# A change to a kernel

A Trainium2 kernel in raw Bass. Each change is traced through the code before it is run; then its result is given, and at the end why.

## The inputs

The reference program's inputs, by name, type and shape:

~~~text
L0_attn_x: float32 [2, 1024, 128]
L0_attn_W_qkv_v: float32 [32, 128]
L0_attn_W_qkv_u: float32 [384, 32]
L0_attn_W_o_v: float32 [32, 128]
L0_attn_W_o_u: float32 [128, 32]
L0_ffn_gate_w: float32 [128, 32]
L0_ffn_shared_gate_w: float32 [128, 256]
L0_ffn_shared_up_w: float32 [128, 256]
L0_ffn_shared_down_w: float32 [256, 128]
L0_ffn_routed_gate_w: float32 [32, 128, 256]
L0_ffn_routed_up_w: float32 [32, 128, 256]
L0_ffn_routed_down_w: float32 [32, 256, 128]
~~~

## The kernel

This version passes the check below. Parts that the changes do not touch are left out, as marked.

~~~python
from contextlib import ExitStack
import concourse.bass as bass
from concourse import mybir
F32 = mybir.dt.float32
BF16 = mybir.dt.bfloat16
I32 = mybir.dt.int32
U32 = mybir.dt.uint32
ALU = mybir.AluOpType
ACT = mybir.ActivationFunctionType
AX_X = mybir.AxisListType.X
P = 128
BANK = 512
TILES = 16
QUADS = TILES // 4
TOKENS = TILES * P
EXPERTS = 32
INNER = 256
WROW = 3 * INNER
PAGE = P // 2
TURNS = EXPERTS
SLOTS = 2 * TURNS * PAGE
assert (TOKENS - 1) // PAGE <= TURNS
ROW = P + 4
BLANKS = 4
BATCH_TILES = TILES // 2
# ... lines 26 to 32 left out
SEQ = 1024
GH = 4
GROUPS = 2 * HEADS // GH
UNITS = 2 * GROUPS
CHUNKS = SEQ // P
# ... lines 38 to 40 left out
STEPS = CHUNKS * GH
# ... lines 42 to 48 left out
SCALE = float(HD) ** -0.5
HEAD_OF_STEP = (2, 3, 0, 1)
GROUP_OF = [u // 2 for u in range(UNITS // 2)] + [STACKS + u % STACKS for u in range(UNITS // 2)]
HALF_OF = [u % 2 for u in range(UNITS // 2)] + [u // STACKS for u in range(UNITS // 2)]
# ... lines 53 to 59 stand in the diff
def blocks_beside(u, c):
    at = [MBLOCKS * (u + 1) + AHEAD + 2 * c + i for i in range(2)]
    return [j for j in at if j < MBLOCKS * UNITS]
# ... lines 63 to 68 left out
def bank_users():
    users, core, late = [(("m", 0), SCORE_BANKS[0])], 1, 0
    for u in range(UNITS):
        for c in range(CHUNKS):
# ... lines 73 to 79 left out
            if c == O_CHUNK and u:
                users.append((("o", u - 1), O_LATE if u == UNITS - 1 else SCORE_BANKS[core % 3]))
                core += 1
            if c == M_CHUNK and u + 1 < UNITS:
                users.append((("m", u + 1), M_LATE if u == UNITS - 2 else SCORE_BANKS[core % 3]))
                core += 1
    return users + [(("o", UNITS - 1), SCORE_BANKS[0])]
# ... lines 87 to 104 left out
def build(nc, x_in, w_qkv_v, w_qkv_ut, w_o_v, w_o_ut, gate_w, sh_gate, sh_up, sh_down, r_gate, r_up, r_down, out):
# ... lines 106 to 110 left out
    with ExitStack() as ctx:
# ... lines 112 to 120 left out
        bank = [pair[i // 2][:, i % 2 * BANK:(i % 2 + 1) * BANK] for i in range(4)]
        bank += [ctx.enter_context(nc.psum_tensor(f"bank{i}", [P, BANK], F32))[:, :] for i in range(4, 8)]
        w_exp = sb("w_exp", [P, EXPERTS * WROW])
        w_sh = sb("w_sh", [P, WROW])
        gate_sb = sb("gate_sb", [P, EXPERTS])
# ... lines 126 to 131 left out
        xres = sb("xres", [P, TILES, P])
        xn = sb("xn", [P, TILES, ROW])
        xnT = sb("xnT", [P, TOKENS])
        y_back = xnT[:, :].rearrange("p (t h) -> p t h", h=P)
        identf = sb("identf", [P, P])
        identb = sb("identb", [P, P], BF16)
        before = sb("before", [P, P], BF16)
        onesb = sb("onesb", [P, P], BF16)
# ... lines 140 to 142 left out
        slot_tile = sb("slot_tile", [P, 1])
        zeros = sb("zeros", [P, EXPERTS + 1])
        empty_row = sb("empty_row", [P, ROW])
        stats = sb("stats", [P, TILES, 6])
        mv = sb("mv", [P, TILES, 2])
        var = sb("var", [P, TILES])
        seed = sb("seed", [P, TILES], I32)
        rstd = sb("rstd", [P, TILES])
        newton = sb("newton", [P, TILES])
        shift = sb("shift", [P, TILES])
        top = sb("top", [P, TILES])
# ... lines 154 to 156 left out
        count_i = sb("count_i", [P, EXPERTS], I32)
        spare_to = sb("spare_to", [P, 2 * EXPERTS + 1])
        spare_at = sb("spare_at", [P, EXPERTS])
        first_slot = sb("first_slot", [P, TILES])
        base_e = sb("base_e", [P, EXPERTS])
        full_to = sb("full_to", [P, EXPERTS])
        count_2 = sb("count_2", [P, EXPERTS], I32)
        more_i = sb("more_i", [P, EXPERTS + 1], I32)
        spare_2 = sb("spare_2", [P, EXPERTS])
        base_2 = sb("base_2", [P, EXPERTS])
        below = sb("below", [P, 2 * EXPERTS])
        eid = sb("eid", [P, 1])
        eid_wrap = sb("eid_wrap", [P, 1])
# ... lines 170 to 186 left out
        by_tile = lambda a: a.rearrange("p (t e) -> p t e", e=EXPERTS)
        v_grp = [arena2[:, i] for i in range(2)]
        v_all = sb("v_all", [P, GROUPS, CHUNKS * GH * (HD + 1)])
        v_all5 = v_all[:, :, :].rearrange("p g (c h d) -> p g c h d", c=CHUNKS, h=GH)
# ... lines 191 to 194 left out
        hit = [by_tile(flat2[:, 0:512]), by_tile(late[0][:, 0:512])]
        cand = [by_tile(flat2[:, 512:1024]), by_tile(late[0][:, 512:1024])]
        place = [by_tile(flat2[:, 1024:1536]), by_tile(late[1][:, 0:512])]
        onehot = [flat2[:, 1536:1792].bitcast(BF16), late[1][:, 512:768].bitcast(BF16)]
# ... lines 199 to 214 left out
        rstd_ready = sem("rstd_ready")
        xn_ready = sem("xn_ready")
# ... lines 217 to 220 left out
        logits_ready = sem("logits_ready")
        top_ready = sem("top_ready")
        escore_ready = sem("escore_ready")
        onehot_ready = sem("onehot_ready")
        ranks_ready = sem("ranks_ready")
        eid_ready = sem("eid_ready")
        eid_row = sem("eid_row")
        woff_ready = sem("woff_ready")
        slots_ready = sem("slots_ready")
# ... lines 230 to 269 left out
        pv_done = sem("pv_done")
# ... lines 271 to 277 left out
        stored = sem("stored")
        xn_tile = lambda t: xn[:, t, 0:P]
        quad = lambda g: slice(4 * g, 4 * g + 4)
# ... lines 281 to 291 stand in the diff
        v_bank = lambda i: bank[(2, 3, 6, 7)[i]]
        values_src = lambda i: v_bank(i).rearrange("p (c g h d) -> p g c h d", c=4, g=HEADS // GH, h=GH)
        values_dst = lambda i, g: v_all5[:, i // 2 * GH + g, 4 * (i % 2):4 * (i % 2) + 4, :, 0:HD]
        block = ctx.enter_context(nc.Block())
        @block.sync
        def _(sp):
            for g in range(QUADS):
                sp.dma_start(xres[:, quad(g), :], quad_rows(x_rows, g)).then_inc(x_loaded[g], 16)
            for dst, src in ((gate_sb[:, :], gate_w), (w_sh[:, 0:INNER], sh_gate), (w_sh[:, INNER:2 * INNER], sh_up),
# ... lines 301 to 304 left out
            sp.dma_start(rows_dram[0].rearrange("(p j k) r -> p j (k r)", p=P, k=BLANKS),
                         blank_rows.unsqueeze(1).broadcast_to([P, SLOTS // P // BLANKS, BLANKS * ROW])).then_inc(prefilled[0], 16)
            w3 = w_exp[:, :].rearrange("p (e w) -> p e w", w=WROW)
# ... lines 308 to 313 left out
            def ffn(n):
                sp.wait_ge(scattered, 16 * TILES * (n + 1))
                def clear(j):
                    sp.dma_start(rows_dram[1][bass.ds(j * P, P), :], empty_row[:, :]).then_inc(prefilled[1], 16)
                def load(j, r):
                    at_least(sp, xeT_ps, n * TURNS + j - 3)
                    at_least(sp, ids_done, n * TURNS + j - 3)
                    sp.dma_start(xe[r][:, :], rows_dram[n].rearrange("(s q) r -> s q r", s=2)[:, bass.ds(j * PAGE, PAGE), :]).then_inc(xe_loaded[r], 16)
# ... lines 322 to 333 left out
                for g in range(QUADS):
                    sp.dma_start(y_back[:, quad(g), :], quad_rows(y_dram[n], g)).then_inc(y_loaded[g], 16)
            def attention():
# ... lines 337 to 347 left out
                def load_stacks(g):
                    r = g % STACKS
                    for a in range(2):
                        row = HALF * a
                        for part, n in enumerate(Q_OF_K):
                            rows = slice(row, row + n * HD)
# ... lines 354 to 358 left out
                            sp.dma_start(k_stack[r][rows, :, :].rearrange("p l t -> p (l t)"),
                                         k.unsqueeze(1).broadcast_to([HD, n, 2 * SEQ])).then_inc(stack_loaded[r], 16)
# ... lines 361 to 382 left out
                for u in range(1, UNITS):
                    load_m(u)
                    done = (u - 1) // 2
                    if u % 2 and 1 <= done <= STACKS:
                        sp.wait_ge(pv_done, CHUNKS * 2 * done)
# ... lines 388 to 391 left out
            for g in range(QUADS):
                sp.wait_ge(out_ready, g + 1)
                sp.dma_start(quad_rows(out_rows, g), xres[:, quad(g), :]).then_inc(stored, 16)
            sp.wait_ge(stored, 16 * QUADS)
        @block.gpsimd
        def _(pool):
            own = Tally(pool_own)
# ... lines 399 to 405 left out
            nc.gpsimd.memset(before[:, :], 1.0)
            nc.gpsimd.memset(onesb[:, :], 1.0)
            nc.gpsimd.memset(zeros[:, :], 0.0)
            nc.gpsimd.memset(spare_to[:, 0:1], 0.0)
            nc.gpsimd.iota(xn[:, :, P:ROW].bitcast(I32), pattern=[[BATCH_TILES * P, 2], [1, BATCH_TILES], [0, 4]],
                           base=0, channel_multiplier=BATCH_TILES)
            nc.gpsimd.iota(slot_tile_i[:, :], pattern=[[0, 1]], base=0, channel_multiplier=PAGE)
            w = own.done(nc.gpsimd.iota(iota_i[:, :], pattern=[[-1, EXPERTS]], base=EXPERTS, channel_multiplier=0))
# ... lines 414 to 417 left out
                                    base=0, pattern=[[-1, P]], channel_multiplier=1)
            nc.gpsimd.affine_select(out=before[:, :], in_=before[:, :], compare_op=ALU.is_gt, fill=0.0,
                                    base=0, pattern=[[1, P]], channel_multiplier=-1)
# ... lines 421 to 427 stand in the diff
                        w = own.done(nc.gpsimd.memset(k_stack[i][top:top + HALF // 2, :, :].bitcast(I32), TWO_BF16_ONES))
                        pool.wait_ge(pool_own, w)
                pool.sem_inc(stacks_cleared, 1)
            def ffn(n):
                pool.wait_ge(prefilled[n], 16 * (1, TURNS)[n])
                for t in range(TILES):
                    if t % 4 == 0:
                        pool.wait_ge(slots_ready, n * QUADS + t // 4 + 1)
# ... lines 436 to 441 stand in the diff
                    nc.gpsimd.indirect_dma_start(
                        y_dram[n], bass.IndirectOffsetOnAxis(slot_token[:, r:r + 1].bitcast(U32), 0),
                        yb[r % 4][:, :], None, bounds_check=TOKENS - 1, oob_is_err=False).then_inc(y_stored[r % 4], 16)
# ... lines 445 to 447 left out
            def attention():
                pool.wait_ge(xn_ready, QUADS + 1)
# ... lines 450 to 452 left out
                pool.wait_ge(pool_own, own.done(last))
                def values(u):
                    src = v_all[:, GROUP_OF[u], :].rearrange("p (c h d) -> p c h d", c=CHUNKS, h=GH)
                    nc.gpsimd.tensor_copy(v_grp[u % 2][:, :, :, 0:HD + 1], src).then_inc(vgrp_ready, 1)
                def m_parts(u):
# ... lines 458 to 462 left out
                    pool.wait_ge(pool_own, own.done(nc.gpsimd.tensor_tensor(mpart_of(0), zero, m, ALU.subtract)))
                    pool.wait_ge(pool_own, own.done(nc.gpsimd.tensor_tensor(rest, m, mpart_of(0), ALU.add)))
                    pool.wait_ge(pool_own, own.done(nc.gpsimd.tensor_tensor(mpart_of(1), zero, rest, ALU.subtract)))
                    pool.wait_ge(pool_own, own.done(nc.gpsimd.tensor_tensor(rest, rest, mpart_of(1), ALU.add)))
                    nc.gpsimd.tensor_tensor(mpart_of(2), zero, rest, ALU.subtract).then_inc(mparts_ready, 1)
                def rest(i):
                    pool.wait_ge(part0_sb, i + 1)
                    nc.gpsimd.tensor_tensor(rest_sb[i % 2], rest_sb[i % 2], part_sb[i % 4][:, 0, :],
                                            ALU.subtract).then_inc(rest_pool_ready, 1)
                def part2(i):
                    pool.wait_ge(part1_sb, i + 1)
                    nc.gpsimd.tensor_tensor(part_sb[i % 4][:, 2, :], rest_sb[i % 2], part_sb[i % 4][:, 1, :],
                                            ALU.subtract).then_inc(part2_sb, 1)
# ... lines 476 to 487 left out
                for u in range(1, UNITS):
                    m_parts(u)
# ... lines 490 to 496 stand in the diff
        @block.scalar
        def _(act):
            def xnT_out(use, g, b):
# ... lines 500 to 506 stand in the diff
                        nc.scalar.activation(xn_tile(t), xres[:, t, :], ACT.Identity, scale=rstd[:, t:t + 1],
                                             bias=shift[:, t:t + 1]).then_inc(xn_act_ready, 1)
                    if g > first:
                        xnT_out(use, g - 1, bank[(g - 1) % 2])
            def score_exp(k):
                first, last = TILES_OF[k]
                act.wait_ge(top_ready, k + 1)
                nc.scalar.activation(escore[:, first:last], top[:, first:last], ACT.Exp, scale=-1.0).then_inc(escore_ready, 1)
            def ffn(n):
                def sh_silu(i):
                    act.wait_ge(shg_ps, 8 * n + i + 1)
# ... lines 518 to 531 stand in the diff
                def x_out(j, r):
                    act.wait_ge(xeT_ps, base + j + 1)
                    at_least(act, gu_ps, base + j - 1)
# ... lines 535 to 560 left out
            def attention():
# ... lines 562 to 603 left out
                def yT_out(g):
                    act.wait_ge(yT_ps, g + 1)
                    nc.scalar.activation(xnT[:, g * BANK:(g + 1) * BANK], bank[1], ACT.Copy).then_inc(yT_ready, 1)
                def unit(u):
                    turns_left = UNITS - u
                    for c in range(CHUNKS):
                        for k in range(GH):
                            i = c * GH + k
                            act.wait_ge(score_ps, STEPS * u + i + 1)
                            at_least(act, pv_done, CHUNKS * u + c - 1)
                            nc.scalar.activation(prob[c % 2 * GH + head_of(u, c, k)], ring_bank("score", STEPS * u + i), ACT.Exp,
                                                 scale=SCALE).then_inc(prob_ready, 1)
                            if i == GH and u:
                                sums_out(u - 1)
# ... lines 618 to 624 stand in the diff
                    nc.scalar.activation(oT[:, :], bank[6], ACT.Copy).then_inc(oT_ready, 1)
                m_out(0)
                nc.scalar.activation(escore[:, :], top[:, :], ACT.Exp)
                for i in range(4):
                    act.wait_ge(parts_stored[i], 32 * part_stores(i))
                for u in range(UNITS):
                    unit(u)
                sums_out(UNITS - 1)
                nc.scalar.activation(escore[:, FIRST_TILES:TILES], top[:, FIRST_TILES:TILES], ACT.Silu)
# ... lines 634 to 638 left out
        def _(dve):
            own = Tally(dve_own)
            def after(ins):
                dve.wait_ge(dve_own, own.done(ins))
            def add_projection(g):
                rows = xres[:, quad(g), :]
                dve.wait_ge(proj_ps, g + 1)
                return nc.vector.tensor_tensor(rows, rows, bank[0].rearrange("p (t h) -> p t h", h=P), ALU.add)\
                    .then_inc(proj_added, 1)
            def statistics(first, last):
                for t in range(4 * first, 4 * last):
                    ins = nc.vector.bn_stats(stats[:, t, :], xres[:, t, :])
                after(ins)
                for t in range(4 * first, 4 * last):
                    ins = nc.vector.bn_aggr(mv[:, t, :], stats[:, t, :])
                after(ins)
            def inverse_std(first, last):
                tiles = slice(4 * first, 4 * last)
                v, r, h = var[:, tiles], rstd[:, tiles], newton[:, tiles]
                after(nc.vector.tensor_scalar(v, mv[:, tiles, 1], EPS, None, ALU.add))
                after(nc.vector.tensor_scalar(seed[:, tiles], v.bitcast(I32), 1, None, ALU.logical_shift_right))
                after(nc.vector.tensor_scalar(r.bitcast(I32), seed[:, tiles], -1.0, float(RSQRT_SEED), ALU.mult, ALU.add))
                for _ in range(NEWTON_STEPS):
                    after(nc.vector.scalar_tensor_tensor(out=h, in0=r, scalar=-0.5, in1=r, op0=ALU.mult, op1=ALU.mult))
                    after(nc.vector.tensor_tensor(h, h, v, ALU.mult))
                    after(nc.vector.scalar_tensor_tensor(out=r, in0=h, scalar=1.5, in1=r, op0=ALU.add, op1=ALU.mult))
            def rows(g, n):
                for t in range(4 * g, 4 * g + n):
                    ins = nc.vector.tensor_scalar(xn_tile(t), xres[:, t, :], mv[:, t, 0:1], rstd[:, t:t + 1],
                                                  ALU.subtract, ALU.mult)
                ins.then_inc(xn_ready, 1)
            def normalize(use, first=0, last=QUADS):
                if use:
                    for g in range(first, last):
                        x = xres[:, quad(g), :]
                        dve.wait_ge(y_loaded[g], 16 * ((use + 1) // 2))
                        ins = nc.vector.scalar_tensor_tensor(out=x, in0=y_back[:, quad(g), :], scalar=0.5, in1=x,
                                                             op0=ALU.mult, op1=ALU.add)
                        if use == 3:
                            ins.then_inc(out_ready, 1)
                    if use == 3:
                        return
# ... lines 681 to 687 stand in the diff
                tiles = slice(4 * first, 4 * last)
                nc.vector.scalar_tensor_tensor(out=shift[:, tiles], in0=mv[:, tiles, 0], scalar=-1.0, in1=rstd[:, tiles],
                                               op0=ALU.mult, op1=ALU.mult).then_inc(rstd_ready, 1)
                for g in range(first, last):
                    rows(g, 3)
            def sh_product(n, i):
                dve.wait_ge(shsilu_sb, 8 * n + i + 1)
                at_least(dve, shy_ps, 4 * n + i // 2 - 1)
                nc.vector.tensor_tensor(h_sh[i // 2 % 2][i % 2], sh_bank(n, i % 2, 1), silu_sb[i % 2], ALU.mult).then_inc(shh_sb, 1)
            def sh_add(n, q):
                dve.wait_ge(shy_ps, 4 * n + q + 1)
# ... lines 699 to 714 stand in the diff
                after(nc.vector.tensor_reduce(rtop[:, tiles], cand[n][:, tiles], AX_X, ALU.max))
                nc.vector.tensor_tensor(by_tile(onehot[n])[:, tiles], rev3, wide(rtop), ALU.is_equal).then_inc(onehot_ready, 1)
            def chances(k):
                tiles = slice(*TILES_OF[k])
                dve.wait_ge(escore_ready, k + 1)
                after(nc.vector.tensor_scalar(escore[:, tiles], escore[:, tiles], 1.0, None, ALU.add))
                after(nc.vector.reciprocal(score[:, tiles], escore[:, tiles]))
            def weigh_rows(k):
                first, last = TILES_OF[k]
                x = xn[:, first:last, 0:P]
                after(nc.vector.tensor_tensor(x, x, score[:, first:last].unsqueeze(2).broadcast_to([P, last - first, P]), ALU.mult))
                after(nc.vector.tensor_scalar(first_slot[:, first:last], rtop[:, first:last], float(-PAGE), float(SLOTS),
                                              ALU.mult, ALU.add))
            def spare_pages(k):
                after(nc.vector.tensor_scalar(spare_at[:, :], rev[:, :], float(PAGE), float(-SLOTS - PAGE), ALU.mult, ALU.add))
                dve.wait_ge(ranks_ready, k + 1)
                after(nc.vector.tensor_scalar(count_i[:, :], counts_at[k], -1.0, 0.0, ALU.add, ALU.max))
# ... lines 732 to 746 stand in the diff
                at, more = place[n][:, q], cand[n][:, q]
# ... lines 748 to 754 stand in the diff
                after(nc.vector.tensor_tensor(at, at, by_tile(onehot[n])[:, q], ALU.mult))
# ... lines 756 to 784 stand in the diff
                    add_projection(last)
                    dve.wait_ge(proj_added, QUADS)
                    statistics(last, QUADS)
                    sh_product(1, 1)
                    inverse_std(last, QUADS)
                    tiles = quad(last)
                    nc.vector.scalar_tensor_tensor(out=shift[:, tiles], in0=mv[:, tiles, 0], scalar=-1.0, in1=rstd[:, tiles],
                                                   op0=ALU.mult, op1=ALU.mult).then_inc(rstd_ready, 1)
# ... lines 793 to 803 stand in the diff
                dve.wait_ge(eid_row, n + 1)
                nc.vector.tensor_copy(woff[:, :], eid_row_at[n]).then_inc(woff_ready, 1)
                sh_product(n, 5)
                sh_add(n, 1)
                sh_product(n, 6)
                sh_product(n, 7)
# ... lines 810 to 816 left out
                def product(j, r):
# ... lines 818 to 820 left out
                    nc.vector.tensor_tensor(h_sb[r % 2].rearrange("p (c i) -> p i c", c=2), by_pair(bank[r % 2][:, INNER:2 * INNER]),
                                            by_pair(silu_sb[r % 2][:, 0:INNER]), ALU.mult).then_inc(h_done, 1)
# ... lines 823 to 842 left out
            def attention():
                normalize(1, 0, 2)
                for i in range(4):
                    dve.wait_ge(part0_sb, i + 1)
                    at_least(dve, part2_sb, i - 1)
                    nc.vector.tensor_tensor(rest_sb[i % 2], bank[4 + i % 4][:, :], part_sb[i % 4][:, 0, :],
                                            ALU.subtract).then_inc(rest_ready, 1)
# ... lines 850 to 856 left out
                normalize(1, 2, 4)
                def row_max(j):
# ... lines 859 to 862 left out
                    nc.vector.tensor_reduce(rowmax[u % 2][:, m:m + 1], pair[j % 2][:, :], AX_X, ALU.max).then_inc(smax_read, 1)
                def store_norm(u):
# ... lines 865 to 870 left out
                    nc.vector.tensor_tensor(dst, o[:, :, :, 0:HD], rden[:, :, :].unsqueeze(3).broadcast_to([P, 4, GH, HD]),
                                            ALU.mult).then_inc(o_normed, 1)
                def unit(u):
                    for c in range(CHUNKS):
                        blocks = blocks_beside(u, c)
                        for j in blocks:
                            row_max(j)
                        if c == O_CHUNK and 0 < u < UNITS - 1:
# ... lines 879 to 885 left out
                for u in range(UNITS):
                    unit(u)
                def yT_out(g):
                    dve.wait_ge(yT_ps, g + 1)
                    nc.vector.tensor_copy(xnT[:, g * BANK:(g + 1) * BANK], bank[1]).then_inc(yT_ready, 1)
                def xnT_out(g):
                    dve.wait_ge(xnT_ps, 2 * QUADS + g + 1)
                    nc.vector.tensor_copy(xnT[:, g * BANK:(g + 1) * BANK], bank[1]).then_inc(xnT_ready, 1)
# ... lines 894 to 899 left out
                inverse_std(0, QUADS - 1)
                for g in range(QUADS - 1):
                    rows(g, 4)
# ... lines 903 to 920 stand in the diff
            normalize(3)
        @block.tensor
        def _(pe):
            pe.wait_ge(consts_ready, 2)
            def transpose_rows(use, g, b):
                pe.wait_ge(xn_ready, use * QUADS + g + 1)
                if use < 2:
                    pe.wait_ge(xn_act_ready, use * QUADS + g + 1)
# ... lines 929 to 932 left out
                ins.then_inc(xnT_ps, 1)
            def logits(n, g):
                if n == 0 and g == 0:
# ... lines 936 to 967 stand in the diff
                pe.wait_ge(smax_read, UNITS * MBLOCKS)
                at_least(pe, yT_ready, g)
# ... lines 970 to 974 left out
            def project_out(g):
                pe.wait_ge(yT_ready, g + 1)
                at_least(pe, proj_added, g)
                if g == QUADS - 1:
                    pe.wait_ge(slots_ready, 2 * QUADS - 1)
                for t in range(4):
                    at = (4 * g + t) * P
                    ins = nc.tensor.matmul(bank[0][:, t * P:(t + 1) * P], xnT[:, at:at + P], w_out[:, :], start=True, stop=True)
                ins.then_inc(proj_ps, 1)
            def ffn(n):
                def sh_up(i, parts=(0, 1)):
                    q, c = i // 2, i % 2
                    for part in parts:
                        if part == 0:
                            at_least(pe, shh_sb, 8 * n + i - 1)
                        ins = nc.tensor.matmul(sh_bank(n, c, part), w_sh[:, part * INNER + c * P:part * INNER + (c + 1) * P],
                                               xnT[:, q * BANK:(q + 1) * BANK], start=True, stop=True)
                        if part == 1:
                            ins.then_inc(shg_ps, 1)
                def sh_down(q, first=0, last=4):
                    pe.wait_ge(shh_sb, 8 * n + 2 * q + 2)
                    at_least(pe, shy_added, 4 * n + q)
                    for t in range(first, last):
# ... lines 998 to 1002 left out
                def page_owners():
                    pe.wait_ge(eid_ready, n + 1)
                    nc.tensor.matmul(eid_row_at[n], eid[:, :], identf[:, :], start=True, stop=True).then_inc(eid_row, 1)
                if n == 0:
                    for g in range(QUADS):
                        at_least(pe, xnT_ready, g - 1)
                        transpose_rows(0, g, bank[g % 2])
# ... lines 1010 to 1024 stand in the diff
                    out_transpose(last)
                    sh_up(0, (1,))
# ... lines 1027 to 1040 stand in the diff
                sh_down(1)
                sh_up(6)
                sh_up(7)
# ... lines 1044 to 1050 left out
                def weights_of(j, count):
                    _, starts = nc.values_load_multi_w_load_instructions(
                        woff[0:1, bass.ds(j, count)], engines=(mybir.EngineType.PE,), min_val=0, max_val=(EXPERTS - 1) * WROW,
                        skip_runtime_bounds_check_because="VectorE takes the minimum of the expert's number and the last one's")
                    return starts
                def gate_up(j, r, e):
                    pe.wait_ge(xeT_sb, base + j + 1)
                    at_least(pe, h_done, base + j - 1)
                    nc.tensor.matmul(bank[r % 2][0:PAGE, :], xeT[r % 2][:, 0:PAGE], w_exp[:, bass.ds(e, 2 * INNER)],
                                     start=True, stop=True)
                    nc.tensor.matmul(bank[r % 2][PAGE:P, :], xeT[r % 2][:, PAGE:P], w_exp[:, j * WROW:j * WROW + 2 * INNER],
# ... lines 1062 to 1068 left out
                def down(j, r, e):
                    pe.wait_ge(hT_done, base + j + 1)
                    at_least(pe, y_done, base + j - 1)
                    for c in range(2):
                        at = 2 * INNER + c * P
                        nc.tensor.matmul(bank[(4, 7)[r % 2]][0:PAGE, 0:P], hT_sb[r % 2][:, c * P:c * P + PAGE],
                                         w_exp[:, bass.ds(e + at, P)], start=(c == 0), stop=(c == 1))
                        ins = nc.tensor.matmul(bank[(4, 7)[r % 2]][PAGE:P, 0:P], hT_sb[r % 2][:, c * P + PAGE:(c + 1) * P],
                                               w_exp[:, j * WROW + at:j * WROW + at + P], start=(c == 0), stop=(c == 1))
# ... lines 1078 to 1095 left out
                for first in range(8, TURNS, 8):
                    e = weights_of(first - 4, 12)
                    for i in range(8):
                        turn(first + i - 1, e[i], e[i + 4])
# ... lines 1100 to 1103 left out
            def attention():
# ... lines 1105 to 1111 left out
                def project_qk(i):
# ... lines 1113 to 1115 left out
                    nc.tensor.matmul(bank[4 + i % 4][:, :], w_qkv[:, qk * P:(qk + 1) * P],
                                     xnT[:, (2 * b + half) * BANK:(2 * b + half + 1) * BANK], start=True, stop=True).then_inc(qk_ps, 1)
                def project_v(i):
                    for c in range(4):
                        t = 4 * i + c
                        ins = nc.tensor.matmul(v_bank(i)[:, c * P:(c + 1) * P], xnT[:, t * P:(t + 1) * P],
# ... lines 1122 to 1133 left out
                def bank_free(kind, i):
                    if USER_BEFORE[kind, i] is None:
                        if kind == "o":
                            pe.wait_ge(proj_added, QUADS - 1)
                        elif BANK_OF[kind, i] in (M_LATE, LATE_BANKS[3]):
                            pe.wait_ge(smax_read, UNITS * MBLOCKS)
# ... lines 1140 to 1147 left out
                def max_scores(j, part):
                    u, (h, t) = j // MBLOCKS, max_block(j % MBLOCKS)
                    g, half, a, l = GROUP_OF[u], HALF_OF[u], h // 2, h % 2
                    rows, r = slice(HALF * a, HALF * a + QK_ROWS), g % STACKS
# ... lines 1152 to 1159 left out
                def scores(u, c, k):
                    h, r, half = head_of(u, c, k), GROUP_OF[u] % STACKS, HALF_OF[u]
                    a, l = h // 2, h % 2
                    rows = slice(HALF * a, HALF * a + QK_ROWS + M_ROWS)
# ... lines 1164 to 1167 left out
                def weigh(u, c, w):
                    cols = slice(w * WEIGHED, (w + 1) * WEIGHED)
# ... lines 1170 to 1173 left out
                    for h in range(GH):
                        ins = nc.tensor.matmul(bank[6][32 * h:32 * (h + 1), cols], v_grp[u % 2][:, c, h, :],
                                               prob[c % 2 * GH + h][:, cols], start=(c == 0 and w == 0),
                                               stop=(c == CHUNKS - 1 and w == PARTS - 1))
                    if w == PARTS - 1:
                        ins.then_inc(pv_done, 1)
# ... lines 1180 to 1189 left out
                def next_norm(g):
# ... lines 1191 to 1193 left out
                def next_logits(g):
                    pe.wait_ge(mT_ready, UNITS)
                    logits(1, g)
# ... lines 1197 to 1203 stand in the diff
                    for c in range(CHUNKS):
                        blocks = blocks_beside(u, c)
                        weighed = (u, c - 1) if c else (u - 1, CHUNKS - 1)
                        for w in range(PARTS):
                            for part in range(2):
                                for j in blocks[w:w + 1]:
# ... lines 1210 to 1218 left out
                        if c == M_CHUNK and u + 1 < UNITS:
                            m_transpose(u + 1)
                        for work, quad_done in beside.get((UNITS - u, c), ()):
# ... lines 1222 to 1234 left out
                for u in range(UNITS):
                    unit(u)
                for w in range(PARTS):
                    weigh(UNITS - 1, CHUNKS - 1, w)
                o_transpose(UNITS - 1)
# ... lines 1240 to 1261 left out
~~~

## The check

Each version is built for the chip and then run in the instruction-level simulator with its race detector on. The run must end, and the outputs must be finite and agree with the reference within bounds. A version can fail by a data race, a semaphore race, a deadlock, NaN or inf, wrong values, a read of memory that it has not written, or a refusal by the build. The simulator fills memory that was never written with NaN and refuses most reads of bytes that still belong to an earlier tile.

## Change 1, to the kernel above

~~~diff
--- before.py
+++ after.py
@@ -53,7 +53,7 @@
 QUAD_OF = [2 * (g // STACKS) + half for g, half in zip(GROUP_OF, HALF_OF)]
 UNITS_BEFORE = [max(u for u in range(UNITS) if QUAD_OF[u] == g) + 1 for g in range(QUADS)]
 FIRST_TILES = 4 * (QUADS - 1)
-TILES_OF = ((0, TILES), (0, FIRST_TILES), (FIRST_TILES, TILES))
+TILES_OF = ((0, TILES // 2), (TILES // 2, TILES), (0, FIRST_TILES), (FIRST_TILES, TILES))
 def max_block(s):
     low_high, pair_of_tile, tile = s % 2, s // 2 % 2, s // 4
     return 2 * low_high + pair_of_tile, tile
@@ -281,11 +281,12 @@
         part_stores = lambda i: 1 if i // 2 % 2 else 3
         sh_bank = lambda n, c, part: bank[(((0, 1), (5, 6)), ((5, 7), (6, 4)))[n][c][part]]
         shy_bank = (bank[7], bank[0])
-        eid_row_at = (bank[4][0:1, P:2 * P], bank[3][0:1, 2 * P:3 * P])
-        ranks_bank = (bank[3], bank[0], bank[3])
-        ranks_at = [ranks_bank[k][:, 0:EXPERTS * (last - first)] for k, (first, last) in enumerate(TILES_OF)]
-        counts_at = (bank[4][:, 0:EXPERTS], bank[0][:, FIRST_TILES * EXPERTS:(FIRST_TILES + 1) * EXPERTS],
-                     bank[3][:, 4 * EXPERTS:5 * EXPERTS])
+        eid_row_at = (bank[3][0:1, 2 * P:3 * P], bank[3][0:1, 2 * P:3 * P])
+        ranks_area = (bank[3], bank[2], bank[0], bank[3])
+        logits_bank = (bank[2], bank[7], bank[2], bank[2])
+        ranks_at = [ranks_area[k][:, 0:EXPERTS * (last - first)] for k, (first, last) in enumerate(TILES_OF)]
+        counts_at = [bank[4][:, 0:EXPERTS]] + [ranks_area[k][:, EXPERTS * (last - first):EXPERTS * (last - first + 1)]
+                                              for k, (first, last) in enumerate(TILES_OF) if k]
         ring_bank = lambda kind, i: bank[BANK_OF[kind, i]]
         m_of_heads = lambda a: a.rearrange("p (a j) -> p a j", a=2)
         mpart_of = lambda c: mpart[:, 0:3 * MBLOCKS].rearrange("p (a c j) -> p a c j", a=2, c=3)[:, :, c, :]
@@ -421,7 +422,6 @@
             nc.gpsimd.tensor_copy(slot_tile[:, :], slot_tile_i[:, :])
             nc.gpsimd.tensor_copy(rev[:, :], iota_i[:, :]).then_inc(consts_ready, 1)
             def clear_stacks():
-                pool.wait_ge(xn_ready, QUADS)
                 pool.wait_ge(pool_own, own.done(nc.gpsimd.memset(v_all[:, :, :], 1.0)))
                 for i in range(STACKS):
                     for top in (HALF // 2, HALF + HALF // 2):
@@ -436,6 +436,8 @@
                     nc.gpsimd.indirect_dma_start(
                         rows_dram[n], bass.IndirectOffsetOnAxis(slot_i[:, t:t + 1].bitcast(U32), 0),
                         xn[:, t, :], None).then_inc(scattered, 16)
+                if n == 0:
+                    clear_stacks()
                 def store(j, r):
                     pool.wait_ge(y_done, n * TURNS + j + 1)
                     pool.sem_inc(stores_begun, 1)
@@ -490,7 +492,6 @@
                     if u + 1 < UNITS:
                         pool.wait_ge(pv_done, CHUNKS * u)
                         values(u + 1)
-            clear_stacks()
             ffn(0)
             attention()
             ffn(1)
@@ -500,7 +501,7 @@
                 act.wait_ge(xnT_ps, use * QUADS + g + 1)
                 nc.scalar.activation(xnT[:, g * BANK:(g + 1) * BANK], b, ACT.Copy).then_inc(xnT_ready, 1)
             def transposed(use, first=0, last=QUADS):
-                act.wait_ge(rstd_ready, (1, 2 + first // 2, 4)[use])
+                act.wait_ge(rstd_ready, (1 + first // 2, 3 + first // 2, 5)[use])
                 for g in range(first, last + 1):
                     if g < last:
                         t = 4 * g + 3
@@ -518,14 +519,16 @@
                     at_least(act, shh_sb, 8 * n + i - 1)
                     nc.scalar.activation(silu_sb[i % 2], sh_bank(n, i % 2, 0), ACT.Silu).then_inc(shsilu_sb, 1)
                 if n == 0:
-                    transposed(0)
+                    transposed(0, 0, 2)
+                    transposed(0, 2, 4)
                     score_exp(0)
+                    score_exp(1)
                 else:
                     for i in range(3):
                         sh_silu(i)
                     transposed(2, QUADS - 1)
                     sh_silu(3)
-                    score_exp(2)
+                    score_exp(3)
                 for i in range(4 * n, 2 * QUADS):
                     sh_silu(i)
                 base = n * TURNS
@@ -618,7 +621,7 @@
                             if i == GH * M_CHUNK + 3 and turns_left > 1:
                                 m_out(u + 1)
                             if turns_left == 1 and i == 27:
-                                score_exp(1)
+                                score_exp(2)
                 def sums_out(u):
                     act.wait_ge(pv_done, CHUNKS * (u + 1))
                     at_least(act, o_ps, u)
@@ -681,7 +684,7 @@
                     after(ins)
                     statistics(first, last)
                 else:
-                    for g in range(QUADS):
+                    for g in range(first, last):
                         dve.wait_ge(x_loaded[g], 16)
                         statistics(g, g + 1)
                 inverse_std(first, last)
@@ -699,16 +702,18 @@
                 nc.vector.scalar_tensor_tensor(out=xres[:, quad(q), :], in0=shy_bank[n].rearrange("p (t h) -> p t h", h=P),
                                                scalar=0.5, in1=xres[:, quad(q), :], op0=ALU.mult, op1=ALU.add)\
                     .then_inc(shy_added, 1)
+            def tops(k):
+                tiles = slice(*TILES_OF[k])
+                if k == 2:
+                    dve.wait_ge(pv_done, CHUNKS * (UNITS - 2))
+                dve.wait_ge(logits_ready, k + 1)
+                nc.vector.tensor_reduce(top[:, tiles], by_tile(logits_bank[k])[:, tiles], AX_X, ALU.max).then_inc(top_ready, 1)
             def choose(k):
                 first, last = TILES_OF[k]
-                n, tiles, count = min(k, 1), slice(first, last), last - first
-                logits = by_tile(bank[2])[:, tiles]
+                n, tiles, count = k // 2, slice(first, last), last - first
+                logits = by_tile(logits_bank[k])[:, tiles]
                 wide = lambda a: a[:, tiles].unsqueeze(2).broadcast_to([P, count, EXPERTS])
                 rev3 = rev[:, :].unsqueeze(1).broadcast_to([P, count, EXPERTS])
-                if k == 1:
-                    dve.wait_ge(pv_done, CHUNKS * (UNITS - 2))
-                dve.wait_ge(logits_ready, k + 1)
-                nc.vector.tensor_reduce(top[:, tiles], logits, AX_X, ALU.max).then_inc(top_ready, 1)
                 dve.wait_ge(top_ready, k + 1)
                 after(nc.vector.tensor_tensor(hit[n][:, tiles], logits, wide(top), ALU.is_equal))
                 after(nc.vector.tensor_tensor(cand[n][:, tiles], hit[n][:, tiles], rev3, ALU.mult))
@@ -732,15 +737,20 @@
                 after(nc.vector.tensor_scalar(count_i[:, :], count_i[:, :], 6, 6, ALU.logical_shift_right, ALU.logical_shift_left))
                 after(nc.vector.tensor_tensor_scan(spare_to[:, 1:EXPERTS + 1], count_i[:, :], zeros[:, 0:EXPERTS], 0.0, ALU.add, ALU.add))
                 after(nc.vector.tensor_tensor(base_e[:, :], spare_to[:, 0:EXPERTS], spare_at[:, :], ALU.add))
-            def more_pages():
-                dve.wait_ge(ranks_ready, 3)
-                after(nc.vector.tensor_scalar(count_2[:, :], counts_at[2], -1.0, 0.0, ALU.add, ALU.max))
+            def used_pages():
+                nc.vector.tensor_scalar(full_to[:, :], count_i[:, :], float(PAGE), None, ALU.add)
+                nc.vector.tensor_copy(more_i[:, 0:1], spare_to[:, EXPERTS:EXPERTS + 1])
+                after(nc.vector.tensor_tensor(spare_2[:, :], spare_at[:, :], count_i[:, :], ALU.subtract))
+                after(nc.vector.tensor_tensor(spare_2[:, :], spare_2[:, :], base_e[:, :], ALU.subtract))
+            def more_pages(k):
+                dve.wait_ge(ranks_ready, k + 1)
+                after(nc.vector.tensor_scalar(count_2[:, :], counts_at[k], -1.0, 0.0, ALU.add, ALU.max))
                 after(nc.vector.tensor_scalar(count_2[:, :], count_2[:, :], 6, 6, ALU.logical_shift_right, ALU.logical_shift_left))
                 after(nc.vector.tensor_tensor(more_i[:, 1:EXPERTS + 1], count_2[:, :], count_i[:, :], ALU.subtract))
                 after(nc.vector.tensor_tensor_scan(spare_to[:, EXPERTS:2 * EXPERTS + 1], more_i[:, :], zeros[:, :], 0.0, ALU.add, ALU.add))
                 after(nc.vector.tensor_tensor(base_2[:, :], spare_to[:, EXPERTS:2 * EXPERTS], spare_2[:, :], ALU.add))
             def place_quad(k, g):
-                n, q = min(k, 1), quad(g)
+                n, q = k // 2, quad(g)
                 first, _ = TILES_OF[k]
                 wide = lambda a: a[:, :].unsqueeze(1).broadcast_to([P, 4, EXPERTS])
                 ranks = by_tile(ranks_at[k])[:, 4 * g - first:4 * g - first + 4]
@@ -748,7 +758,7 @@
                 after(nc.vector.scalar_tensor_tensor(out=at, in0=ranks, scalar=float(PAGE), in1=wide(base_e),
                                                      op0=ALU.is_ge, op1=ALU.mult))
                 after(nc.vector.tensor_tensor(at, ranks, at, ALU.add))
-                if k == 2:
+                if k % 2:
                     after(nc.vector.tensor_tensor(more, ranks, wide(full_to), ALU.is_ge))
                     after(nc.vector.tensor_tensor(more, more, wide(base_2), ALU.mult))
                     after(nc.vector.tensor_tensor(at, at, more, ALU.add))
@@ -756,29 +766,37 @@
                 after(nc.vector.tensor_reduce(slot_f[:, q], at, AX_X, ALU.add))
                 nc.vector.tensor_tensor(slot_i[:, q], slot_f[:, q], first_slot[:, q], ALU.add).then_inc(slots_ready, 1)
             def page_owners(n):
-                regions = (n + 1) * EXPERTS
-                after(nc.vector.tensor_scalar(below[:, 0:regions], spare_to[:, 1:regions + 1], slot_tile[:, 0:1], None, ALU.is_le))
-                after(nc.vector.tensor_reduce(eid[:, :], below[:, 0:regions], AX_X, ALU.add))
-                ins = nc.vector.tensor_scalar(eid[:, :], eid[:, :], float(regions - 1), float(WROW), ALU.min, ALU.mult)
-                if n:
-                    after(ins)
-                    after(nc.vector.tensor_scalar(eid_wrap[:, :], eid[:, :], float(EXPERTS * WROW), float(-EXPERTS * WROW),
-                                                  ALU.is_ge, ALU.mult))
-                    ins = nc.vector.tensor_tensor(eid[:, :], eid[:, :], eid_wrap[:, :], ALU.add)
-                ins.then_inc(eid_ready, 1)
+                regions = 2 * EXPERTS
+                after(nc.vector.tensor_scalar(below[:, :], spare_to[:, 1:regions + 1], slot_tile[:, 0:1], None, ALU.is_le))
+                after(nc.vector.tensor_reduce(eid[:, :], below[:, :], AX_X, ALU.add))
+                after(nc.vector.tensor_scalar(eid[:, :], eid[:, :], float(regions - 1), float(WROW), ALU.min, ALU.mult))
+                after(nc.vector.tensor_scalar(eid_wrap[:, :], eid[:, :], float(EXPERTS * WROW), float(-EXPERTS * WROW),
+                                              ALU.is_ge, ALU.mult))
+                nc.vector.tensor_tensor(eid[:, :], eid[:, :], eid_wrap[:, :], ALU.add).then_inc(eid_ready, 1)
             def ffn(n):
                 dve.wait_ge(consts_ready, 2)
                 if n == 0:
-                    normalize(0)
+                    normalize(0, 0, 2)
+                    normalize(0, 2, 4)
+                    tops(0)
                     choose(0)
                     chances(0)
+                    weigh_rows(0)
+                    tops(1)
+                    spare_pages(0)
+                    place_quad(0, 0)
+                    place_quad(0, 1)
                     sh_product(0, 0)
-                    weigh_rows(0)
-                    spare_pages(0)
-                    for g in range(QUADS):
-                        place_quad(0, g)
-                        if g < 3:
-                            sh_product(0, g + 1)
+                    used_pages()
+                    choose(1)
+                    chances(1)
+                    weigh_rows(1)
+                    sh_product(0, 1)
+                    more_pages(1)
+                    place_quad(1, 2)
+                    sh_product(0, 2)
+                    place_quad(1, 3)
+                    sh_product(0, 3)
                 else:
                     last = QUADS - 1
                     sh_product(1, 0)
@@ -793,11 +811,12 @@
                     rows(last, 3)
                     sh_product(1, 2)
                     sh_product(1, 3)
-                    choose(2)
-                    chances(2)
-                    weigh_rows(2)
-                    more_pages()
-                    place_quad(2, last)
+                    tops(3)
+                    choose(3)
+                    chances(3)
+                    weigh_rows(3)
+                    more_pages(3)
+                    place_quad(3, last)
                 page_owners(n)
                 sh_add(n, 0)
                 sh_product(n, 4)
@@ -903,18 +922,16 @@
                 store_norm(UNITS - 2)
                 for g in range(QUADS - 1):
                     xnT_out(g)
-                choose(1)
-                chances(1)
-                weigh_rows(1)
-                spare_pages(1)
-                place_quad(1, 0)
+                tops(2)
+                choose(2)
+                chances(2)
+                weigh_rows(2)
+                spare_pages(2)
+                place_quad(2, 0)
                 store_norm(UNITS - 1)
-                place_quad(1, 1)
-                place_quad(1, 2)
-                nc.vector.tensor_scalar(full_to[:, :], count_i[:, :], float(PAGE), None, ALU.add)
-                nc.vector.tensor_copy(more_i[:, 0:1], spare_to[:, EXPERTS:EXPERTS + 1])
-                after(nc.vector.tensor_tensor(spare_2[:, :], spare_at[:, :], count_i[:, :], ALU.subtract))
-                after(nc.vector.tensor_tensor(spare_2[:, :], spare_2[:, :], base_e[:, :], ALU.subtract))
+                place_quad(2, 1)
+                place_quad(2, 2)
+                used_pages()
             ffn(0)
             attention()
             ffn(1)
@@ -936,32 +953,35 @@
                     pe.wait_ge(small_loaded, 16 * 8)
                 pe.wait_ge(xnT_ready, 2 * n * QUADS + g + 1)
                 for t in range(4 * g, 4 * g + 4):
-                    ins = nc.tensor.matmul(bank[2][:, t * EXPERTS:(t + 1) * EXPERTS], xnT[:, t * P:(t + 1) * P], gate_sb[:, :],
+                    ins = nc.tensor.matmul(logits_bank[2 * n + g // 2][:, t * EXPERTS:(t + 1) * EXPERTS], xnT[:, t * P:(t + 1) * P], gate_sb[:, :],
                                            start=True, stop=True)
-                if g >= QUADS - 1 - n:
+                if 4 * g + 4 in (TILES_OF[2 * n][1], TILES):
                     ins.then_inc(logits_ready, 1)
             def ranks(k):
                 first, last = TILES_OF[k]
-                hot, own = onehot[min(k, 1)], ranks_at[k]
+                hot, behind = onehot[k // 2], k % 2
                 here = hot[:, first * EXPERTS:last * EXPERTS]
                 pe.wait_ge(onehot_ready, k + 1)
-                if k == 1:
+                if k == 2:
                     pe.wait_ge(o_normed, UNITS - 1)
-                if k < 2:
+                if not behind:
                     for t in range(last):
                         nc.tensor.matmul(counts_at[k], onesb[:, :], hot[:, t * EXPERTS:(t + 1) * EXPERTS],
                                          start=(t == 0), stop=(t == last - 1))
-                nc.tensor.matmul(own, before[:, :], here, start=(k < 2), stop=False)
-                blocks = last - first + (k == 2)
+                nc.tensor.matmul(ranks_at[k], before[:, :], here, start=not behind, stop=False)
+                blocks = last - first + behind
                 for d in range(1, blocks):
-                    ins = nc.tensor.matmul(ranks_bank[k][:, d * EXPERTS:blocks * EXPERTS], onesb[:, :], here[:, 0:(blocks - d) * EXPERTS],
+                    ins = nc.tensor.matmul(ranks_area[k][:, d * EXPERTS:blocks * EXPERTS], onesb[:, :], here[:, 0:(blocks - d) * EXPERTS],
                                            start=False, stop=(d == blocks - 1))
                 ins.then_inc(ranks_ready, 1)
-            def ranks_behind():
-                pe.wait_ge(slots_ready, 2 * QUADS - 1)
-                for t in range(FIRST_TILES):
-                    hot = onehot[1][:, t * EXPERTS:(t + 1) * EXPERTS].unsqueeze(1).broadcast_to([P, 5, EXPERTS])
-                    nc.tensor.matmul(bank[3][:, 0:5 * EXPERTS].rearrange("p (b e) -> p b e", e=EXPERTS), onesb[:, :], hot,
+            def ranks_behind(k):
+                first, last = TILES_OF[k]
+                blocks = last - first + 1
+                if k == 3:
+                    pe.wait_ge(slots_ready, 2 * QUADS - 1)
+                for t in range(first):
+                    hot = onehot[k // 2][:, t * EXPERTS:(t + 1) * EXPERTS].unsqueeze(1).broadcast_to([P, blocks, EXPERTS])
+                    nc.tensor.matmul(ranks_area[k][:, 0:blocks * EXPERTS].rearrange("p (b e) -> p b e", e=EXPERTS), onesb[:, :], hot,
                                      start=(t == 0), stop=False)
             def out_transpose(g):
                 pe.wait_ge(o_normed, UNITS_BEFORE[g])
@@ -1010,15 +1030,17 @@
                         if g:
                             logits(0, g - 1)
                     logits(0, QUADS - 1)
+                    ranks(0)
                     sh_up(0)
-                    ranks(0)
+                    ranks_behind(1)
                     sh_up(1)
+                    ranks(1)
                     sh_up(2)
                     sh_up(3)
                     sh_down(0)
-                    page_owners()
                     sh_up(4)
                     sh_up(5)
+                    page_owners()
                 else:
                     last = QUADS - 1
                     sh_up(0, (0,))
@@ -1027,14 +1049,14 @@
                     project_out(last)
                     sh_up(1)
                     sh_up(2)
-                    ranks_behind()
+                    ranks_behind(3)
                     sh_up(3)
                     transpose_rows(2, last, bank[1])
                     pe.wait_ge(proj_added, QUADS)
                     sh_down(0, 0, 2)
                     logits(1, last)
                     sh_down(0, 2, 4)
-                    ranks(2)
+                    ranks(3)
                     sh_up(4)
                     sh_up(5)
                     page_owners()
@@ -1197,7 +1219,7 @@
                 beside = {(2, 4): [(out_transpose, 0)], (2, 5): [(project_out, 0), (out_transpose, 1)],
                           (2, 6): [(project_out, 1), (out_transpose, 2)], (2, 7): [(project_out, 2)],
                           (1, 2): [(next_norm, 0)], (1, 3): [(next_logits, 0), (next_norm, 1)],
-                          (1, 4): [(next_logits, 1), (next_norm, 2)], (1, 5): [(next_logits, 2)], (1, 7): [(ranks, 1)]}
+                          (1, 4): [(next_logits, 1), (next_norm, 2)], (1, 5): [(next_logits, 2)], (1, 7): [(ranks, 2)]}
                 def unit(u):
                     pe.wait_ge(vgrp_ready, u + 1)
                     pe.wait_ge(m_loaded[u % 2], 32 * (u // 2 + 1))
~~~

### Trace

1. Hunks in order.
   - `TILES_OF` becomes (0,8), (8,16), (0,12), (12,16).
   - `eid_row_at[0]` moves from bank 4 to bank 3. `ranks_area` is banks 3, 2, 0, 3 and `logits_bank` is banks 2, 7, 2, 2. `counts_at[1]` is bank 2, columns 256:288.
   - Pool: `clear_stacks` loses its `xn_ready` wait and moves behind the scatters of `ffn(0)`.
   - ACT: `rstd_ready` thresholds change, `transposed(0)` is split, and there are four `score_exp` calls.
   - DVE: `normalize(0)` is split, `tops` is taken out of `choose`, `used_pages` and `more_pages(k)` are named, `page_owners` always takes 64 regions, and the order of `ffn(0)` is new.
   - PE: `logits` picks its bank and its increments by k, `ranks` and `ranks_behind` take k, and `page_owners` follows `sh_up(5)`.

2. Semaphore counts.
   - `rstd_ready`: `normalize(0,0,2)` gives 1, `normalize(0,2,4)` gives 2, the two `normalize(1,...)` calls give 3 and 4, and `ffn(1)` gives 5. ACT waits for 1, 2, 3, 4 and 5 through `(1 + first // 2, 3 + first // 2, 5)[use]`. These agree.
   - `logits_ready`: with n=0 the test `4 * g + 4 in (8, 16)` fires at g=1 and g=3. With n=1, `(12, 16)` fires at g=2 and g=3. The four increments match `k + 1` for k=0..3.
   - `top_ready`, `escore_ready`, `onehot_ready` and `ranks_ready` each advance once per k, in the order 0, 1, 2, 3.
   - `slots_ready`: quads 0 and 1 from k=0, quads 2 and 3 from k=1, then 5, 6, 7 from k=2 and 8 from k=3. `ranks_behind(3)` still waits for 7.

3. Could the split normalization deadlock? PE at g=2 runs `transpose_rows(0,2)`, which needs `xn_ready` 3 and `xn_act_ready` 3, before `logits(0,1)`. DVE runs both `normalize` calls before `tops(0)`, so the rows come. ACT's first call runs g=0, 1, 2: tiles 3 and 7, then `xnT_out` of 0 and 1. Its second call runs g=2, 3, 4: tiles 11 and 15, then `xnT_out` of 2 and 3. PE's `at_least(pe, xnT_ready, g - 1)` needs at most 2 at g=3, which the first ACT call supplies. No cycle arises.

4. Could the rest of `ffn(0)` deadlock?
   - PE order: `ranks(0)`, `sh_up(0)`, `ranks_behind(1)`, `sh_up(1)`, `ranks(1)`, `sh_up(2)`, `sh_up(3)`, `sh_down(0)`, `sh_up(4)`, `sh_up(5)`, `page_owners`.
   - `ranks(0)` needs `choose(0)`, which needs `logits_ready` 1 only. ACT's `score_exp(1)` needs `tops(1)`, whose logits precede `ranks(0)` on PE. DVE reaches `tops(1)` after `chances(0)`, which needs only `score_exp(0)`.
   - `sh_product(0,0)` needs `sh_up(0)` and ACT's `sh_silu(0)`, which is past `score_exp(1)`. `sh_product(0,1)` needs `sh_up(1)`, which waits for no later DVE work.
   - `ranks(1)` needs `choose(1)`, which precedes `more_pages(1)`. `sh_up(3)` needs `shh_sb` 2, and `sh_product(0,1)` precedes `more_pages(1)` too. `sh_up(5)` needs 4, from `sh_product(0,3)`, ahead of DVE's `page_owners`.
   - `sh_product(0,4)` needs `shy_ps` 1 from `sh_down(0)`, whose needs are `shh_sb` 2. Every wait looks backwards.

5. Bank 2: does `ranks_behind(1)` overwrite logits still being read? The half k=0 reads columns 0:256 in `tops(0)` and in the `hit` operation of `choose(0)`. Both precede the `onehot_ready` increment on DVE, and `hit` is awaited through `after`. PE passes `pe.wait_ge(onehot_ready, k + 1)` in `ranks(0)` before `ranks_behind(1)`. The overwrite is ordered. Logits for tiles 8..15 are in bank 7, so PE does not write bank 2 while `tops(0)` reads it.

6. Bank 7: it is also `shy_bank[0]`. The logits there are read by `tops(1)` and `choose(1)`. `sh_down(0)` waits for `shh_sb` 2, made by `sh_product(0,1)`, which DVE issues after `choose(1)`; the `after` waits there complete the `hit` read. That ordering holds, and no bank collision, as the Trainium skill's PSUM page defines it, appears.

7. Bank 3: ranks for k=0 occupy columns 0:256, the eid row 256:384. Its `start=True` clears bits in that bank, yet the k=0 group has ended by then, and data stays. PE writes it after `eid_ready`, behind all `place_quad` reads on DVE. Could a later PE transpose overwrite it before the `woff` copy? The expert turns' banks are partly left out. PE runs `sh_up(7)` first, whose part 0 waits for `shh_sb` 6, from `sh_product(n,5)`; DVE issues that after `nc.vector.tensor_copy(woff[:, :], eid_row_at[n])`. `sh_up(6)` and `sh_down(1)` use banks 0, 1 and 7. This orders the copy before every turn.

8. Accumulation in bank 2. The Trainium skill's PSUM page says `first_mm` clears bits over the whole bank in the quadrants written and later matmuls without it add where the bit is set. `ranks_behind(1)` starts at t=0 over 9×32=288 columns, then adds t=1..7. The intervening `sh_up(1)` writes banks 5 and 6, so the bits survive. `ranks(1)` adds with `start=not behind`, i.e. False: `before` into 0:256, then d=1 adds blocks 0..7 into 1..8, and d=8 adds block 0 into block 8. Block 8 thus holds all sixteen tiles' counts, which is `counts_at[1]`. 288 columns fit one bank.

9. Slot arithmetic. `first_slot` is 2048+64e and `spare_at` is -64e-2112. With k=0, rank≥64 gives slot rank-64+spare_to[e]. With k=1, ranks at or above `full_to` = count_i+64 add `base_2`, giving rank-64-count_i+spare_to[32+e], the second region's start. `more_i[0]` carries the first scan's end, so the second scan continues from it. Ranks between 64 and `full_to` land in pages reserved by the first half. Total spare pages stay within floor sums ≤31.

10. `page_owners(0)` reads `spare_to[:, 1:65]`. Columns 33..64 are written by `more_pages(1)` earlier, so nothing unwritten is read. Indices ≥32 wrap through `eid_wrap`. `full_to`, `spare_2` and `more_i[:, 0:1]` come from `used_pages`, before `more_pages(1)`. In `place_quad`, `4 * g - first` is 0 and 4 for quads 2 and 3. Each DVE instruction has at most one PSUM tensor input.

11. `weigh_rows(0)` overwrites `xn` tiles 0..7 that PE transposed: it follows `logits_ready` 1, and PE matmuls complete in order. `weigh_rows(1)` follows `logits_ready` 2. Both precede their quads' `slots_ready`, so scatters take weighted rows.

12. Does the later `clear_stacks` hit live bytes? `k_stack` allocation is left out. The ones it wrote formerly had to survive all of `ffn(0)` to be used in attention, so `ffn(0)` cannot write those bytes. Any earlier contents were dead by `xn_ready` 4, and the pool now passes `slots_ready` 4 first, which follows it. Waiters on `stacks_cleared` are unseen; the scatters ahead need only `prefilled[0]` and `slots_ready`.

13. For n=1, `tops(2)` keeps the `pv_done` wait, `logits(1,g)` selects index 2 or 3, both bank 2, and `counts_at[2]` is still bank 0, 384:416; `counts_at[3]` is bank 3, 128:160. `hit`, `cand` and `onehot` use `k // 2`, giving 0,0,1,1. These carry over unchanged.

14. Weighing: no fault was found. The riskiest new access is `ranks_behind(1)` in the logits' bank 2, closed by `pe.wait_ge(onehot_ready, k + 1)` in `ranks(0)`; next is bank 7, closed by `sh_down(0)`'s `shh_sb` wait. What remains is unseen aliasing and unseen waiters on `stacks_cleared`. The forecast is a pass.

Verdict before the run: it passes the check (chance of passing: 88 in 100).

### Result

The version passed the check. It also gave the right result on a Trainium2 chip.

## Why change 1 passed

A near version failed with a data race:

~~~text
PsumBankConflict: PSUM bank conflict (core 0): DVE READ(pair1) and the earlier PE WRITE(pair1) both use PSUM bank 2, partitions 0-31, and nothing orders them: the earlier instruction is PE instruction #28 and engine DVE is only synchronized with PE instructions through #20.
Prior Instruction I-5306 :  PE Matmult out=[dt.float32@pair1_set+352:[[1024, 128], [1, 32]]] in=[dt.float32@gate_sb_set:[[32, 128], [1, 32]], dt.float32@xnT_set+1408:[[2048, 128], [1, 128]]] start_tensor_calc=True stop_tensor_calc=True tile_size=(128, 128) tile_position=(0, 0) 
[cut]
~~~

From that version to this one:

~~~diff
--- before.py
+++ after.py
@@ -283,5 +283,6 @@
         shy_bank = (bank[7], bank[0])
         eid_row_at = (bank[3][0:1, 2 * P:3 * P], bank[3][0:1, 2 * P:3 * P])
-        ranks_area = (bank[3], bank[4][:, P:], bank[0], bank[3])
+        ranks_area = (bank[3], bank[2], bank[0], bank[3])
+        logits_bank = (bank[2], bank[7], bank[2], bank[2])
         ranks_at = [ranks_area[k][:, 0:EXPERTS * (last - first)] for k, (first, last) in enumerate(TILES_OF)]
         counts_at = [bank[4][:, 0:EXPERTS]] + [ranks_area[k][:, EXPERTS * (last - first):EXPERTS * (last - first + 1)]
@@ -707,9 +708,9 @@
                     dve.wait_ge(pv_done, CHUNKS * (UNITS - 2))
                 dve.wait_ge(logits_ready, k + 1)
-                nc.vector.tensor_reduce(top[:, tiles], by_tile(bank[2])[:, tiles], AX_X, ALU.max).then_inc(top_ready, 1)
+                nc.vector.tensor_reduce(top[:, tiles], by_tile(logits_bank[k])[:, tiles], AX_X, ALU.max).then_inc(top_ready, 1)
             def choose(k):
                 first, last = TILES_OF[k]
                 n, tiles, count = k // 2, slice(first, last), last - first
-                logits = by_tile(bank[2])[:, tiles]
+                logits = by_tile(logits_bank[k])[:, tiles]
                 wide = lambda a: a[:, tiles].unsqueeze(2).broadcast_to([P, count, EXPERTS])
                 rev3 = rev[:, :].unsqueeze(1).broadcast_to([P, count, EXPERTS])
@@ -953,5 +954,5 @@
                 pe.wait_ge(xnT_ready, 2 * n * QUADS + g + 1)
                 for t in range(4 * g, 4 * g + 4):
-                    ins = nc.tensor.matmul(bank[2][:, t * EXPERTS:(t + 1) * EXPERTS], xnT[:, t * P:(t + 1) * P], gate_sb[:, :],
+                    ins = nc.tensor.matmul(logits_bank[2 * n + g // 2][:, t * EXPERTS:(t + 1) * EXPERTS], xnT[:, t * P:(t + 1) * P], gate_sb[:, :],
                                            start=True, stop=True)
                 if 4 * g + 4 in (TILES_OF[2 * n][1], TILES):
~~~

The place that could break most easily is the new overlap. DVE now reads the first half's logits after `logits_ready` reaches 1, while PE may still be writing logits for tiles 8 to 15.

The line that keeps it right is `logits_bank = (bank[2], bank[7], bank[2], bank[2])`. Tiles 0 to 7 go to bank 2 and tiles 8 to 15 to bank 7, and `tops` and `choose` read `logits_bank[k]`.

The near version wrote all sixteen tiles to `bank[2]`. Its message names a DVE read against I-5306, a PE matmul at `pair1_set+352` with `xnT_set+1408`. Since 352/32 = 11 and 1408/128 = 11, that is tile 11, in the second half. The DVE instruction is not named; it is likely the reduction in `tops(0)` or the `hit` operation of `choose(0)`. The columns differ, but the message calls the shared bank a conflict, and the Trainium skill's page on PSUM says that two engines on one bank and quadrant collide whatever the columns.

`ranks_behind(1)` later reuses bank 2, but `ranks(0)` has waited for `onehot_ready` 1, after both reads. `sh_down(0)` overwrites bank 7 only after `shh_sb` 2, which DVE gives after `choose(1)`.

The trace in hindsight. Step 5 decided it: "Logits for tiles 8..15 are in bank 7, so PE does not write bank 2 while `tops(0)` reads it", together with the `onehot_ready` order; step 6 closes bank 7's reuse. 

Step 14 ranked `ranks_behind(1)` first, whereas the near run failed on the logits writes that step 5 had closed. Step 12 rested on left-out lines: the allocation of `k_stack` and the waiters on `stacks_cleared`. The pass settles both doubts for the simulator, and the result reports a right run on the chip too.

To carry over. When one wait over a PSUM result is split so that a reader starts after the first half, check whether PE still writes the second half into the same bank, because disjoint columns in one bank and quadrant still collide.
